# A change to a kernel

A Trainium2 kernel in raw Bass. Each change is traced through the code before it is run; then its result is given, and at the end why.

## The inputs

From the reference program:

~~~python
kernel_name = 'mk_vit_tower_d1_tok_img256_03ee64'
~~~

The reference program's inputs, by name, type and shape:

~~~text
x: float32 [4, 256, 56, 56]
L0_tok_w1: float32 [768, 256]
L0_tok_b1: float32 [768]
L0_tok_w2: float32 [256, 256]
L0_tok_b2: float32 [256]
L0_tok_pos_emb: float32 [7, 7]
L0_attn_qkv_w: float32 [256, 768]
L0_attn_qkv_b: float32 [768]
L0_attn_proj_w: float32 [256, 256]
L0_attn_proj_b: float32 [256]
L0_attn_rpb_table: float32 [127, 8]
L0_ffn_attention_mask: float32 [8, 1, 1, 4096]
L0_ffn_wr: float32 [256, 1]
L0_ffn_br: float32 [1]
L0_ffn_w1: float32 [256, 1024]
L0_ffn_b1: float32 [1024]
L0_ffn_w2: float32 [1024, 256]
L0_ffn_b2: float32 [256]
~~~

## The kernel

This version passes the check below. Parts that the changes do not touch are left out, as marked.

~~~python
from contextlib import ExitStack
import concourse.bass as bass
from concourse import mybir
ALU = mybir.AluOpType
# ... lines 5 to 10 stand in the diff
CT = C // 128
SIDE = 56
N = SIDE * SIDE
NH = 8
DH = C // NH
WS = 4
GROUP = SIDE // 2 * WS
UNIT = 2 * GROUP
UNITS = B * N // UNIT
HALFROW = SIDE // 2
CH = 448
CHUNKS = B * N // CH
PER_IMAGE = N // CH
QT = 112
NQ = CH // QT
G = 2
HG = NH // G
FIRST = 64
KT = 1 + (N - FIRST) // 128
SLOTS = 5
STACK = 3 * DH
HID = 4 * C
HT = HID // 128
KEEP = max(1, N // 2) - 1
# ... lines 35 to 37 left out
def view(dram, offset, dims):
    return bass.AP(dram.tensor, offset, dims)
ONE = 1
def start_counts(nc, sems, more=None):
    with nc.Block() as block:
        @block.vector
        def _(dve):
            for s in sems:
                dve.sem_inc(s, ONE)
            for s, uses in (more or {}).items():
                dve.sem_inc(s, uses)
def setup_tables(nc, d):
    with ExitStack() as ctx:
        sb = lambda n, s, t=F32: ctx.enter_context(nc.sbuf_tensor(n, s, t))
        sem = lambda n: ctx.enter_context(nc.semaphore(n))
# ... lines 53 to 63 left out
        def table(v, offset, dims):
# ... lines 65 to 125 left out
def window_attention(nc, d):
    with ExitStack() as ctx:
        sb = lambda n, s, t=F32: ctx.enter_context(nc.sbuf_tensor(n, s, t))
        ps = lambda n, s: ctx.enter_context(nc.psum_tensor(n, s, F32))
        sems = []
        def sem(name):
            sems.append(ctx.enter_context(nc.semaphore(name)))
            return sems[-1]
# ... lines 134 to 136 left out
        ident = sb("ident", [128, 128])
        ones = sb("ones", [GROUP, DH])
        tab = sb("tab", [GROUP, 2, CT, GROUP])
        tab_odd = sb("tab_odd", [GROUP, 2, CT, GROUP])
        xT = [sb(f"xT{i}", [128, CT, UNIT]) for i in range(2)]
# ... lines 142 to 153 left out
        consts_in, id_zero, id_set, ones_set, odd_in = (
            sem("consts_in"), sem("id_zero"), sem("id_set"), sem("ones_set"), sem("odd_in"))
# ... lines 156 to 168 left out
        def _(sp):
            sp.dma_start(w[:, :, :], d.w_tok.rearrange("(t p) n -> p t n", p=128)).then_inc(consts_in, 16)
            sp.dma_start(bias_col[:, :], d.b_tok[0:2 * C].rearrange("(t p) -> p t", p=128),
                         allow_slow_non_contiguous=True).then_inc(consts_in, 16)
# ... lines 173 to 183 left out
            def store(m, u):
                sp.wait_ge(normalized, ONE + 4 * m + 2 * u + 2)
                sp.dma_start(d.a1[2 * m + u], oT[u][:, :, :]).then_inc(o_out[u], 16)
            def load(m, u):
                sp.wait_ge(qkv_ready, ONE + JOBS * (2 * m + u + 1))
                sp.dma_start(xT[u][:, :, :], d.x[2 * m + u + 2]).then_inc(x_in[u], 16)
# ... lines 190 to 255 left out
            def turn(n, half):
                k = 2 * n + half
                pe.wait_ge(prob_ready, ONE + k + 1)
                pe.wait_ge(o_kept, ONE + k)
                for h in range(NH):
                    mm = nc.tensor.transpose(ps_t[0:GROUP, h // 4, (h % 4) * GROUP:(h % 4 + 1) * GROUP],
                                             prob[half][:, h, :], ident[0:GROUP, 0:GROUP])
                mm.then_inc(t_ready, 1)
# ... lines 264 to 395 left out
        sb = lambda n, s, t=F32: ctx.enter_context(nc.sbuf_tensor(n, s, t))
        ps = lambda n, s: ctx.enter_context(nc.psum_tensor(n, s, F32))
        sems = []
        def sem(name):
            sems.append(ctx.enter_context(nc.semaphore(name)))
            return sems[-1]
# ... lines 402 to 406 left out
        ident = sb("ident2", [128, 128])
# ... lines 408 to 415 left out
        xn = sb("xn", [QT, NQ, C])
        xnT = sb("xnT", [128, CT, CH])
        full = [sb(f"full{i}", [128, CH]) for i in range(2)]
        hi = [sb(f"hi{i}", [128, CH], F32R) for i in range(2)]
        lo = [sb(f"lo{i}", [128, CH], F32R) for i in range(2)]
        v = sb("v_rows", [QT, NQ, C])
        ps_h = ps("ps_h", [128, 2, 512])
        ps_x = ps("ps_x", [128, 2, 512])
        ps_q = ps("ps_q2", [128, 2, 512])
        ps_v = ps("ps_v", [128, 2, 512])
        consts_in, id_zero, id_set, half_set = sem("consts_in2"), sem("id_zero2"), sem("id_set2"), sem("half_set")
        a_in = [sem(f"a_in{i}") for i in range(2)]
        h_ready, h_kept, h_out = sem("h_ready"), sem("h_kept"), sem("h_out")
        stats_ready, mv_ready, veps_ready, rstd_ready, xn_ready = (
            sem("stats_ready"), sem("mv_ready"), sem("veps_ready"), sem("rstd_ready"), sem("xn_ready"))
        xT_ready, xT_kept, q_ready, full_ready, hi_ready, lo_ready, parts_out = (
            sem("xT_ready"), sem("xT_kept"), sem("q_ready"), sem("full_ready"), sem("hi_ready"), sem("lo_ready"),
            [sem(f"parts_out{i}") for i in range(2)])
# ... lines 434 to 447 left out
            def load(m, i):
                for u in range(2):
                    sp.dma_start(aT[i][:, u, :, :], d.a1[2 * m + u]).then_inc(a_in[i], 16)
# ... lines 451 to 501 left out
            def hidden(m, i):
                pe.wait_ge(a_in[i], ONE + 16 * (m - i) + 32)
                pe.wait_ge(h_kept, ONE + 2 * m)
                for r in range(NQ):
                    for c in range(CT):
                        mm = nc.tensor.matmul(ps_h[0:QT, r // 2, (r % 2) * C:(r % 2 + 1) * C],
                                              aT[i][:, r // 2, c, (r % 2) * QT:(r % 2 + 1) * QT], w_out[:, c, :],
                                              start=(c == 0), stop=(c == CT - 1))
                    if r % 2:
                        mm.then_inc(h_ready, 1)
            def turn(m):
                pe.wait_ge(xn_ready, ONE + NQ * (m + 1))
                pe.wait_ge(xT_kept, ONE + CT * m)
                for c in range(CT):
                    for r in range(NQ):
                        mm = nc.tensor.transpose(ps_x[:, c, r * QT:(r + 1) * QT], xn[:, r, c * 128:(c + 1) * 128],
                                                 ident[0:QT, 0:QT])
                    mm.then_inc(xT_ready, 1)
# ... lines 520 to 616 left out
BLK = 128
# ... lines 618 to 620 left out
TILE_BLOCK = [7 * s // 2 for s in range(PER_IMAGE)]
# ... lines 622 to 633 left out
        at = entries.index(e)
# ... lines 635 to 643 left out
    slots = [[(e, 0) for e in range(a, z)] for a, z in zip(begins, ends)]
    slots[-1] += [(e, 1) for e in range(SPILLS[-1])]
    return entries, slots
def full_attention(nc, d):
    with ExitStack() as ctx:
        sb = lambda n, s, t=F32: ctx.enter_context(nc.sbuf_tensor(n, s, t))
        ps = lambda n, s: ctx.enter_context(nc.psum_tensor(n, s, F32))
        sems = []
        def sem(name):
            sems.append(ctx.enter_context(nc.semaphore(name)))
            return sems[-1]
# ... lines 655 to 661 left out
        ident = sb("ident3", [128, 128])
        ident_r = sb("ident_r", [128, 128], F32R)
        ones = sb("ones3", [128, 2, DH])
# ... lines 665 to 678 left out
        id_zero, id_set, idr_set, ones_set, rows_set, tops_set = (
            sem("id_zero3"), sem("id_set3"), sem("idr_set"), sem("ones_set3"), sem("rows_set"), sem("tops_set"))
# ... lines 681 to 685 left out
        o_kept, den_kept, recip_done, out_ready = sem("o_kept3"), sem("den_kept"), sem("recip_done"), sem("out_ready")
        out_out = [sem(f"out_out{u}") for u in range(2)]
        HALVES = PER_IMAGE * PHASES
        TILES = HG * KT
# ... lines 690 to 695 left out
        entries, slots = max_entries()
# ... lines 697 to 715 left out
        FIRST_ROUND = 0
# ... lines 717 to 782 left out
            def store(x):
                sp.wait_ge(out_ready, ONE + x.h + 1)
                sp.dma_start(d.a2[G * PER_IMAGE * x.b + G * x.s + x.g], out[x.v][:, :]).then_inc(out_out[x.v], 16)
# ... lines 786 to 866 left out
        def _(pe):
# ... lines 868 to 885 left out
            def weigh(x, t):
# ... lines 887 to 891 left out
                for j in range(HG):
                    mm = nc.tensor.matmul(ps_o[j * DH:(j + 1) * DH, 0:CH], values[x.u][:, t, j * DH:(j + 1) * DH],
                                          prob[:, t % SLOTS, j, :], start=(t == 0), stop=(t == KT - 1))
                mm.then_inc(tile_used, 1)
            def total(x, k):
                if k == 0:
                    pe.wait_ge(den_kept, ONE + x.h)
                else:
                    pe.wait_ge(summed, ONE + x.h * ADDS_HALF + sum(ADDS[:k]))
                for j in range(HG):
                    moving = prob[:, 0, j, :] if k == 0 else tile_sum[(k - 1) % 2][:, j, :]
                    mm = nc.tensor.matmul(ps_d[j * DH:(j + 1) * DH, 0:CH], ones[:, int(k > 0), :], moving,
                                          start=(k == 0), stop=(k == SUMS))
                mm.then_inc(d_used, 1)
            def fill(y, e, next_phase):
# ... lines 907 to 910 left out
                if kind == "turn":
                    pair, = what
                    pe.wait_ge(shift_ready, ONE + 2 * PER_IMAGE * p + 2 * group + pair + 1)
                    base = TILE_BLOCK[group]
# ... lines 915 to 929 left out
                at = 4 * BLK if ahead else BLK * (r - TILE_BLOCK[group])
                rows = min(BLK, N - BLK * r)
# ... lines 932 to 935 left out
                mm = nc.tensor.matmul(o[:, 0:CH], tile[0:STACK, j, at:at + rows], keys[u][0:STACK, j, c * CH:(c + 1) * CH],
                                      start=True, stop=not corner, skip_group_check=corner)
                if corner:
                    mm = nc.tensor.matmul(o[:, CH - BLK:CH], corner_hi[:, j, :], ident_r[:, :],
# ... lines 940 to 953 left out
            def half(x):
                y = after(x)
                slot = [(e, n) for e, n in slots[y.s] if not (n and last_phase(y))] if x.has_next else []
                done = 0
# ... lines 958 to 983 left out
        def _(act):
# ... lines 985 to 988 left out
            def half(x):
                for t in range(KT):
                    at, k = keys_of(t)
# ... lines 992 to 1008 left out
        def _(dve):
            def take(y, e, next_phase):
# ... lines 1011 to 1020 left out
                rows = min(BLK, N - BLK * r)
# ... lines 1022 to 1041 left out
            def half(x):
                y = after(x)
                slot = [(e, n) for e, n in slots[y.s] if not (n and last_phase(y))] if x.has_next else []
                pieces = [scores * len(slot) // TILES for scores in RECIP_SCORES]
                for at in range(len(slot) + 1):
# ... lines 1047 to 1051 left out
                    if at < len(slot):
                        take(y, *slot[at])
            nc.vector.memset(tops[:, :, :, :], 0.0).then_inc(tops_set, 1)
            nc.vector.memset(shift[:, :, :, :], 0.0).then_inc(tops_set, 1)
            nc.vector.memset(ones[0:FIRST, 0, :], 1.0).then_inc(ones_set, 1)
            nc.vector.memset(ones[FIRST:128, 0, :], 0.0).then_inc(ones_set, 1)
            for u in range(2):
                nc.vector.memset(values[u][FIRST:128, 0, :], 0.0).then_inc(ones_set, 1)
            nc.vector.memset(prob[FIRST:128, 0, :, :], 0.0).then_inc(ones_set, 1)
            dve.wait_ge(tops_set, ONE + 2)
            for e in range(slots[0][-1][0] + 1):
                take(Half(FIRST_ROUND, 0), e, 0)
            halves(dve, half)
            end = HALVES - 1
# ... lines 1066 to 1079 stand in the diff
        sems = []
        def sem(name):
            sems.append(ctx.enter_context(nc.semaphore(name)))
            return sems[-1]
        w = sb("w_proj", [128, CT, C])
# ... lines 1085 to 1091 stand in the diff
        h1b = sb("h1_biased", [QT, NQ, C])
        h2 = [sb(f"h2{i}", [QT, NQ, C]) for i in range(2)]
        stats = sb("stats4", [QT, NQ, 6])
# ... lines 1095 to 1097 left out
        rstd = sb("rstd4", [QT, NQ])
        xn = [sb(f"xn4{i}", [QT, NQ, C]) for i in range(2)]
        base = [sb(f"base{i}", [QT, NQ, C]) for i in range(2)]
# ... lines 1101 to 1116 stand in the diff
            sp.dma_start(w[:, :, :], d.w_proj.rearrange("(t p) n -> p t n", p=128)).then_inc(consts_in, 16)
            sp.dma_start(bias[:, :, :], view(d.b_proj, 0, [[0, QT], [0, NQ], [1, C]])).then_inc(consts_in, 16)
            sp.dma_start(w_gate[:, :], view(d.w_gate, 0, [[0, QT], [1, C]])).then_inc(consts_in, 16)
            sp.dma_start(b_gate[:, :], view(d.b_gate, 0, [[0, QT], [1, 1]])).then_inc(consts_in, 16)
            def load(m, i):
                for g in range(G):
                    sp.dma_start(aT[i][:, g, :], d.a2[2 * m + g]).then_inc(a_in[i], 16)
# ... lines 1124 to 1130 stand in the diff
                for i in range(2):
                    m = 2 * m2 + i
                    sp.wait_ge(biased, ONE + m + 1)
                    sp.wait_ge(h_ready, ONE + 2 * m + 2)
                    load(m + 2, i)
                    store(m, i)
            store(CHUNKS - 2, 0)
# ... lines 1138 to 1154 stand in the diff
            def add_bias(m, i):
                pool.wait_ge(a_in[i], ONE + 24 * (m - i) + 48)
                pool.wait_ge(h_kept, ONE + 2 * m)
                nc.gpsimd.tensor_tensor(h1b[:, :, :], h1[i][:, :, :], bias[:, :, :], ALU.add).then_inc(biased, 1)
# ... lines 1159 to 1161 left out
            def add_base(m, i):
                pool.wait_ge(xn_ready, ONE + NQ * (m + 1))
                pool.wait_ge(base_out[i], ONE + 8 * (m - i))
                nc.gpsimd.tensor_tensor(base[i][:, :, :], h2[i][:, :, :], xn[i][:, :, :], ALU.add).then_inc(base_ready, 1)
            add_bias(0, 0)
            with pool.Fori(0, CHUNKS // 2 - 1) as m2:
                for i in range(2):
                    m = 2 * m2 + i
# ... lines 1170 to 1175 left out
            root(CHUNKS - 1)
            add_base(CHUNKS - 1, 1)
# ... lines 1178 to 1223 stand in the diff
                                            h1b[:, 2 * a:2 * a + 2, :].rearrange("p r c -> p (r c)"),
                                            ALU.add).then_inc(h_kept, 1)
                dve.wait_ge(h_kept, ONE + 2 * m + 2)
# ... lines 1227 to 1229 left out
                nc.vector.tensor_tensor(both[:, :, :], stats[:, :, 1:3], stats[:, :, 4:6], ALU.add).then_inc(mv_ready, 1)
                nc.vector.tensor_tensor(apart[:, :], stats[:, :, 1], stats[:, :, 4], ALU.subtract).then_inc(mv_ready, 1)
                dve.wait_ge(mv_ready, ONE + 5 * m + 2)
                nc.vector.tensor_scalar(mean[:, :], both[:, :, 0], 0.5, None, ALU.mult).then_inc(mv_ready, 1)
                nc.vector.tensor_scalar(within[:, :], both[:, :, 1], 1.0 / C, EPS, ALU.mult,
                                        ALU.add).then_inc(mv_ready, 1)
                nc.vector.scalar_tensor_tensor(out=between[:, :], in0=apart[:, :], scalar=0.25, in1=apart[:, :],
                                               op0=ALU.mult, op1=ALU.mult).then_inc(mv_ready, 1)
# ... lines 1238 to 1244 stand in the diff
                for r in range(NQ):
                    dve.wait_ge(xn_ready, ONE + NQ * m + r + 1)
                    nc.vector.tensor_tensor_reduce(product[:, r, :], xn[i][:, r, :], w_gate[:, :], 1.0, 0.0, ALU.mult,
                                                   ALU.add, dots[:, r:r + 1]).then_inc(dots_ready, 1)
                dve.wait_ge(dots_ready, ONE + NQ * (m + 1))
                nc.vector.tensor_scalar(gates, dots[:, :], b_gate[:, 0:1], None, ALU.add).then_inc(gate_ready, 1)
            flat = gate[:, :, :].rearrange("p b i -> p (b i)")
            with dve.Fori(0, CHUNKS // 2) as m2:
# ... lines 1253 to 1430 stand in the diff
    def scratch(name, shape, dt=F32):
        return nc.dram_tensor(name, shape, dt, kind="Internal").ap()
    d.win_bias = scratch("win_bias", [4, GROUP, GROUP])
    d.negs = scratch("negs", [28, 28])
    d.skew = scratch("skew", [NH * 128 * 257])
    d.corner = scratch("corner_parts", [G, 128, 2, HG, 128])
    d.a1 = scratch("window_out", [UNITS, 128, CT, UNIT])
    d.h1 = scratch("hidden1", [CHUNKS, QT, NQ, C])
    d.q = scratch("q_parts", [G, 2, 128, B * N])
    d.k = scratch("k_parts", [G, 2, 128, B * N])
# ... lines 1441 to 1448 stand in the diff
    full_attention(nc, d)
    gated_ffn(nc, d)
def kernel(**inputs):
# ... lines 1452 to 1455 left out
    def rolled(x, axis):
        k = WS // 2
        head, tail = np.split(x, [k], axis=axis)
        return np.concatenate([tail, head], axis=axis)
# ... lines 1460 to 1493 left out
~~~

## The check

Each version is built for the chip and then run in the instruction-level simulator with its race detector on. The run must end, and the outputs must be finite and agree with the reference within bounds. A version can fail by a data race, a semaphore race, a deadlock, NaN or inf, wrong values, a read of memory that it has not written, or a refusal by the build. The simulator fills memory that was never written with NaN and refuses most reads of bytes that still belong to an earlier tile.

## Change 1, to the kernel above

~~~diff
--- before.py
+++ after.py
@@ -5,6 +5,8 @@
 ACT = mybir.ActivationFunctionType
 AX = mybir.AxisListType
 F32 = mybir.dt.float32
+I32 = mybir.dt.int32
+U32 = mybir.dt.uint32
 F32R = mybir.dt.float32r
 B = 4
 C = 256
@@ -1066,14 +1068,22 @@
             keep_out(end, end % 2)
             for piece in range(RECIPS):
                 recip(end, piece)
+PAY = C + 2
+COEF, TOKEN = C, C + 1
+UT = 98
+UNIT_ROWS = NQ * UT
+FFN_UNITS = (KEEP + 1) // UNIT_ROWS
+TILES = N // QT
+DIGIT = 3
+STEPS = [max(0, 31 - DIGIT * (k + 1)) for k in range(-(-31 // DIGIT))]
 def gated_ffn(nc, d):
     with ExitStack() as outer:
         osb = lambda n, s, t=F32: outer.enter_context(nc.sbuf_tensor(n, s, t))
-        xnT = osb("xnT4", [128, CHUNKS, CT, CH])
-        gate = osb("gate", [QT, B, PER_IMAGE * NQ])
-        project_out(nc, d, xnT, gate)
-        ffn(nc, d, xnT, gate)
-def project_out(nc, d, xnT, gate):
+        pay = osb("pay", [QT, CHUNKS * NQ, PAY])
+        gate = osb("gate", [QT, B, TILES])
+        project_out(nc, d, pay, gate)
+        ffn(nc, d, pay, gate)
+def project_out(nc, d, pay, gate):
     with ExitStack() as ctx:
         sb = lambda n, s, t=F32: ctx.enter_context(nc.sbuf_tensor(n, s, t))
         ps = lambda n, s: ctx.enter_context(nc.psum_tensor(n, s, F32))
@@ -1085,7 +1095,6 @@
         bias = sb("bias_proj", [QT, NQ, C])
         w_gate = sb("w_gate", [QT, C])
         b_gate = sb("b_gate", [QT, 1])
-        ident = sb("ident4", [128, 128])
         minus_half = sb("minus_half4", [QT, NQ])
         aT = [sb(f"aT4{i}", [128, G, CH]) for i in range(2)]
         h1 = [sb(f"h1b{i}", [QT, NQ, C]) for i in range(2)]
@@ -1101,16 +1110,15 @@
         product = sb("product", [QT, NQ, C])
         dots = sb("dots", [QT, NQ])
         ps_h = ps("ps_h4", [128, 2, 512])
-        ps_x = ps("ps_x4", [128, 2, 512])
-        consts_in, id_zero, id_set, half_set = sem("consts_in4"), sem("id_zero4"), sem("id_set4"), sem("half_set4")
+        consts_in, half_set = sem("consts_in4"), sem("half_set4")
         a_in = [sem(f"a_in4{i}") for i in range(2)]
         biased, h_ready, h_kept = sem("biased"), sem("h_ready4"), sem("h_kept4")
         stats_ready, mv_ready, veps_ready, rstd_ready, xn_ready = (
             sem("stats_ready4"), sem("mv_ready4"), sem("veps_ready4"), sem("rstd_ready4"), sem("xn_ready4"))
-        xT_ready, xT_kept, base_ready = sem("xT_ready4"), sem("xT_kept4"), sem("base_ready")
+        base_ready, pay_kept = sem("base_ready"), sem("pay_kept")
         base_out = [sem(f"base_out{i}") for i in range(2)]
-        dots_ready, gate_ready, gate_out = sem("dots_ready"), sem("gate_ready"), sem("gate_out")
-        start_counts(nc, sems, {base_ready: 1, xT_ready: CT})
+        dots_ready, gate_ready = sem("dots_ready"), sem("gate_ready")
+        start_counts(nc, sems, {base_ready: 1, pay_kept: 1})
         block = ctx.enter_context(nc.Block())
         @block.sync
         def _(sp):
@@ -1124,7 +1132,7 @@
                 sp.dma_start(h1[i][:, :, :], d.h1[m]).then_inc(a_in[i], 16)
             def store(m, i):
                 sp.wait_ge(base_ready, ONE + m + 2)
-                sp.dma_start(d.base[m], base[i][:, :, :]).then_inc(base_out[i], 16)
+                sp.dma_start(d.out[m].rearrange("(i p) c -> p i c", p=QT), base[i][:, :, :]).then_inc(base_out[i], 16)
             load(0, 0)
             load(1, 1)
             with sp.Fori(0, CHUNKS // 2 - 1) as m2:
@@ -1138,17 +1146,8 @@
             store(CHUNKS - 1, 1)
             for i in range(2):
                 sp.wait_ge(base_out[i], ONE + 8 * CHUNKS)
-            sp.wait_ge(gate_ready, ONE + CHUNKS)
-            for b in range(B):
-                sp.dma_start(d.gate[b].rearrange("(i p) -> p i", p=QT), gate[:, b, :],
-                             allow_slow_non_contiguous=True).then_inc(gate_out, 16)
-            sp.wait_ge(gate_out, ONE + 16 * B)
         @block.gpsimd
         def _(pool):
-            nc.gpsimd.memset(ident[:, :], 0.0).then_inc(id_zero, 1)
-            pool.wait_ge(id_zero, ONE + 1)
-            nc.gpsimd.affine_select(out=ident[:, :], in_=ident[:, :], compare_op=ALU.not_equal, fill=1.0, base=0,
-                                    pattern=[[-1, 128]], channel_multiplier=1).then_inc(id_set, 1)
             nc.gpsimd.memset(minus_half[:, :], -0.5).then_inc(half_set, 1)
             pool.wait_ge(half_set, ONE + 1)
             pool.wait_ge(consts_in, ONE + 64)
@@ -1178,46 +1177,36 @@
         @block.tensor
         def _(pe):
             pe.wait_ge(consts_in, ONE + 64)
-            pe.wait_ge(id_set, ONE + 1)
-            def hidden(m, i):
+            def hidden(m, i, first=False):
                 pe.wait_ge(a_in[i], ONE + 24 * (m - i) + 48)
-                pe.wait_ge(h_kept, ONE + 2 * m)
                 for r in range(NQ):
+                    if r % 2 == 0 and not first:
+                        pe.wait_ge(h_kept, ONE + 2 * m - 1 + r // 2)
                     for c in range(CT):
                         mm = nc.tensor.matmul(ps_h[0:QT, r // 2, (r % 2) * C:(r % 2 + 1) * C],
                                               aT[i][:, c, r * QT:(r + 1) * QT], w[:, c, :],
                                               start=(c == 0), stop=(c == CT - 1))
                     if r % 2:
                         mm.then_inc(h_ready, 1)
-            def turn(m, i):
-                pe.wait_ge(xn_ready, ONE + NQ * (m + 1))
-                pe.wait_ge(xT_kept, ONE + CT * m)
-                for c in range(CT):
-                    for r in range(NQ):
-                        mm = nc.tensor.transpose(ps_x[:, c, r * QT:(r + 1) * QT], xn[i][:, r, c * 128:(c + 1) * 128],
-                                                 ident[0:QT, 0:QT])
-                    mm.then_inc(xT_ready, 1)
-            hidden(0, 0)
-            with pe.Fori(0, CHUNKS // 2 - 1) as m2:
-                hidden(2 * m2 + 1, 1)
-                turn(2 * m2, 0)
-                hidden(2 * m2 + 2, 0)
-                turn(2 * m2 + 1, 1)
-            hidden(CHUNKS - 1, 1)
-            turn(CHUNKS - 2, 0)
-            turn(CHUNKS - 1, 1)
+            hidden(0, 0, True)
+            hidden(1, 1)
+            with pe.Fori(1, CHUNKS // 2) as m2:
+                for i in range(2):
+                    hidden(2 * m2 + i, i)
         @block.scalar
         def _(act):
-            with act.Fori(0, CHUNKS) as m:
-                for c in range(CT):
-                    act.wait_ge(xT_ready, ONE + CT * (m + 1) + c + 1)
-                    nc.scalar.activation(xnT[:, m, c, :], ps_x[:, c, 0:CH], ACT.Copy).then_inc(xT_kept, 1)
+            with act.Fori(0, CHUNKS // 2) as m2:
+                for i in range(2):
+                    m = 2 * m2 + i
+                    act.wait_ge(xn_ready, ONE + NQ * (m + 1))
+                    nc.scalar.activation(pay[:, bass.ds(m * NQ, NQ), 0:C], xn[i][:, :, :], ACT.Copy).then_inc(pay_kept, 1)
         @block.vector
         def _(dve):
             dve.wait_ge(consts_in, ONE + 64)
             def norm(m, i, gates):
                 dve.wait_ge(biased, ONE + m + 1)
                 dve.wait_ge(base_ready, ONE + m)
+                dve.wait_ge(pay_kept, ONE + m)
                 for a in range(2):
                     dve.wait_ge(h_ready, ONE + 2 * m + a + 1)
                     nc.vector.tensor_tensor(h2[i][:, 2 * a:2 * a + 2, :].rearrange("p r c -> p (r c)"), ps_h[0:QT, a, :],
@@ -1238,7 +1227,6 @@
                 dve.wait_ge(mv_ready, ONE + 5 * (m + 1))
                 nc.vector.tensor_tensor(veps[:, :], within[:, :], between[:, :], ALU.add).then_inc(veps_ready, 1)
                 dve.wait_ge(rstd_ready, ONE + m + 1)
-                dve.wait_ge(xT_ready, ONE + CT * m)
                 for r in range(NQ):
                     nc.vector.tensor_scalar(xn[i][:, r, :], h2[i][:, r, :], mean[:, r:r + 1], rstd[:, r:r + 1],
                                             ALU.subtract, ALU.mult).then_inc(xn_ready, 1)
@@ -1253,178 +1241,311 @@
                 for i in range(2):
                     m = 2 * m2 + i
                     norm(m, i, flat[:, bass.ds(m * NQ, NQ)])
-def ffn(nc, d, xnT, gate):
+def ffn(nc, d, pay, gate):
     with ExitStack() as ctx:
         sb = lambda n, s, t=F32: ctx.enter_context(nc.sbuf_tensor(n, s, t))
         ps = lambda n, s: ctx.enter_context(nc.psum_tensor(n, s, F32))
-        sems = []
-        def sem(name):
-            sems.append(ctx.enter_context(nc.semaphore(name)))
-            return sems[-1]
-        TILES = N // QT
+        sem = lambda n: ctx.enter_context(nc.semaphore(n))
+        UNITS5 = B * FFN_UNITS
+        TALLY_STEP, FIRST_TRIAL, STEP_OPS = 3, 8, 6
+        SEARCH_STEP = FIRST_TRIAL + 3
+        SPARE_STEP = FIRST_TRIAL + STEP_OPS * len(STEPS) + 3
+        EQUAL_STEP, CHOSEN_STEP, LAST_STEP = SPARE_STEP + 1, SPARE_STEP + 6, SPARE_STEP + 16
+        WAYS = 1 << DIGIT
+        COLS = B * TILES
         w_up = sb("w_up", [128, CT, HID])
         w_down = sb("w_down", [128, HT, C])
         b_up = sb("b_up", [128, HT])
-        b_down = sb("b_down", [QT, C])
-        row = [sb(f"gate_row{i}", [QT, N]) for i in range(2)]
-        own = sb("own", [QT, TILES])
-        hits = sb("hits", [QT, 2, N], mybir.dt.bfloat16)
-        ties = sb("ties", [QT, 2, QT], mybir.dt.bfloat16)
-        count = sb("count", [QT, TILES, 4])
-        rank = sb("rank", [QT, TILES])
-        kept = sb("kept", [QT, TILES])
+        b_down = sb("b_down", [UT, 2, C])
+        ident = sb("ident5", [128, 128])
+        ones = sb("ones5", [QT, QT])
         earlier = sb("earlier", [QT, QT])
-        base = [sb(f"base5{i}", [QT, NQ, C]) for i in range(3)]
-        coefs = [sb(f"coefs{i}", [QT, TILES]) for i in range(2)]
-        hT = sb("hT", [128, HT, CH])
-        y = sb("y", [QT, NQ, C])
-        out = sb("out5", [QT, NQ, C])
+        tiles_before = sb("tiles_before", [COLS, B, TILES])
+        place = sb("place", [QT, B, TILES], I32)
+        digits = sb("digits", [QT, WAYS], I32)
+        table = sb("table", [QT, len(STEPS), WAYS], I32)
+        positive = sb("positive", [QT, COLS])
+        tally = sb("tally", [QT, B])
+        sign = sb("sign", [QT, B])
+        wanted = sb("wanted", [QT, B])
+        sized = sb("sized", [QT, B, TILES])
+        trial = sb("trial", [QT, B, WAYS], I32)
+        reached = sb("reached", [QT, B, WAYS, TILES])
+        counts = sb("counts", [QT, B, WAYS])
+        passed = sb("passed", [QT, B, WAYS])
+        found = sb("found", [QT, B, WAYS])
+        level = sb("level", [QT, B])
+        limit = sb("limit", [QT, B])
+        above = sb("above", [QT, B, TILES])
+        equal = sb("equal", [QT, B, TILES])
+        spare = sb("spare", [QT, B])
+        totals = [sb(f"totals{k}", [COLS, QT]) for k in range(2)]
+        fits = sb("fits", [QT, B, TILES])
+        chosen = sb("chosen", [QT, B, TILES])
+        local = sb("local", [QT, B, TILES])
+        left = sb("left", [QT, B, TILES])
+        moved = sb("moved", [QT, B, TILES])
+        slot = sb("slot", [QT, B, TILES])
+        slot_rows = sb("slot_rows", [QT, COLS], U32)
+        xs = [sb(f"xs{i}", [UT, NQ, PAY]) for i in range(3)]
+        xT = [sb(f"xT5{i}", [128, CT, UNIT_ROWS]) for i in range(2)]
+        hT = [sb(f"hT{i}", [128, HT, UNIT_ROWS]) for i in range(2)]
+        y = sb("y", [UT, NQ, C])
+        out = [sb(f"out5{i}", [UT, NQ, C]) for i in range(2)]
+        ps_x = ps("ps_x5", [128, 2, 512])
         ps_h = ps("ps_h5", [128, 4, 512])
-        ps_y = ps("ps_y", [128, 4, 512])
-        base_in = [sem(f"base_in{i}") for i in range(3)]
-        row_in = [sem(f"row_in{i}") for i in range(2)]
-        consts_in, h_ready, h_kept = sem("consts_in5"), sem("h_ready5"), sem("h_kept5")
-        y_ready, y_kept, out_ready, out_out = sem("y_ready"), sem("y_kept"), sem("out_ready5"), sem("out_out5")
-        tri_one, tri_set, zero_set = sem("tri_one"), sem("tri_set"), sem("zero_set5")
-        own_ready, counted, ranked, kept_ready, coefs_ready = (
-            sem("own_ready"), sem("counted"), sem("ranked"), sem("kept_ready"), sem("coefs_ready"))
-        start_counts(nc, sems)
+        ps_y = ps("ps_y", [128, 2, 512])
+        consts_in = sem("consts_in5")
+        id_zero, id_set, ones_set, tri_one, tri_set, span_one, span_cut, span_set, place_set, digits_set, tokens_set = (
+            sem("id_zero5"), sem("id_set5"), sem("ones_set5"), sem("tri_one"), sem("tri_set"), sem("span_one"),
+            sem("span_cut"), sem("span_set"), sem("place_set"), sem("digits_set"), sem("tokens_set"))
+        step, counted = sem("step"), sem("counted")
+        slots_ready = sem("slots_ready")
+        rows_in_slots = [sem(f"rows_in_slots{b}") for b in range(B)]
+        xs_in = [sem(f"xs_in{i}") for i in range(3)]
+        x_ready, x_kept, h_ready, h_kept, y_ready, y_kept, out_ready = (
+            sem("x_ready"), sem("x_kept"), sem("h_ready5"), sem("h_kept5"), sem("y_ready"), sem("y_kept"),
+            sem("out_ready5"))
+        out_out = [sem(f"out_out5{i}") for i in range(2)]
         block = ctx.enter_context(nc.Block())
-        OPS = 4 * TILES - 2
-        BUFFER = [j % 2 for j in range(PER_IMAGE - 1)] + [2]
-        USES = [BUFFER.count(i) for i in range(3)]
+        flat = "p b i -> p (b i)"
         @block.sync
         def _(sp):
-            sp.dma_start(row[0][:, :], view(d.gate, 0, [[0, QT], [1, N]])).then_inc(row_in[0], 16)
             sp.dma_start(w_up[:, :, :], d.w_up.rearrange("(t p) n -> p t n", p=128)).then_inc(consts_in, 16)
             sp.dma_start(w_down[:, :, :], d.w_down.rearrange("(t p) n -> p t n", p=128)).then_inc(consts_in, 16)
             sp.dma_start(b_up[:, :], d.b_up.rearrange("(t p) -> p t", p=128),
                          allow_slow_non_contiguous=True).then_inc(consts_in, 16)
-            sp.dma_start(b_down[:, :], view(d.b_down, 0, [[0, QT], [1, C]])).then_inc(consts_in, 16)
-            sp.dma_start(row[1][:, :], view(d.gate, N, [[0, QT], [1, N]])).then_inc(row_in[1], 16)
-            def load(m, i):
-                sp.dma_start(base[i][:, :, :], d.base[m]).then_inc(base_in[i], 16)
-            def store(m):
-                sp.wait_ge(out_ready, ONE + NQ * (m + 1))
-                sp.dma_start(d.out[m].rearrange("(i p) c -> p i c", p=QT), out[:, :, :]).then_inc(out_out, 16)
-            def image(b, last=False):
-                for j in range(PER_IMAGE):
-                    after = [k for k in range(j + 1, j + 1 + PER_IMAGE) if BUFFER[k % PER_IMAGE] == BUFFER[j]][0]
-                    store(PER_IMAGE * b + j)
-                    if after < PER_IMAGE or not last:
-                        load(PER_IMAGE * b + after, BUFFER[j])
-            for j, i in [(0, 0), (1, 1), (PER_IMAGE - 1, 2)]:
-                load(j, i)
-            for b in range(B):
-                if 2 <= b + 1 < B:
-                    sp.wait_ge(counted, ONE + OPS * b)
-                    sp.dma_start(row[(b + 1) % 2][:, :], view(d.gate, (b + 1) * N, [[0, QT], [1, N]])
-                                 ).then_inc(row_in[(b + 1) % 2], 16)
-                image(b, b == B - 1)
-            sp.wait_ge(out_out, ONE + 16 * CHUNKS)
+            sp.dma_start(b_down[:, :, :], view(d.b_down, 0, [[0, UT], [0, 2], [1, C]])).then_inc(consts_in, 16)
+            for u in range(UNITS5):
+                b, k = divmod(u, FFN_UNITS)
+                if k == 0:
+                    sp.wait_ge(rows_in_slots[b], 16 * TILES)
+                if u >= 3:
+                    sp.wait_ge(out_out[(u - 3) % 2], 16 * NQ * ((u - 3) // 2 + 1))
+                rows = d.slots[b * N + k * UNIT_ROWS:b * N + (k + 1) * UNIT_ROWS]
+                sp.dma_start(xs[u % 3][:, :, :], rows.rearrange("(r p) c -> p r c", p=UT)).then_inc(xs_in[u % 3], 16)
+            for i in range(2):
+                sp.wait_ge(out_out[i], 16 * NQ * (UNITS5 // 2))
         @block.gpsimd
         def _(pool):
+            nc.gpsimd.iota(digits[:, :], pattern=[[1, WAYS]], base=0, channel_multiplier=0).then_inc(digits_set, 1)
+            nc.gpsimd.memset(ones[:, :], 1.0).then_inc(ones_set, 1)
+            nc.gpsimd.iota(place[:, :, :], pattern=[[0, B], [QT, TILES]], base=0, channel_multiplier=1).then_inc(place_set, 1)
             nc.gpsimd.memset(earlier[:, :], 1.0).then_inc(tri_one, 1)
-            pool.wait_ge(tri_one, ONE + 1)
+            pool.wait_ge(tri_one, 1)
             nc.gpsimd.affine_select(out=earlier[:, :], in_=earlier[:, :], compare_op=ALU.is_gt, fill=0.0, base=0,
-                                    pattern=[[-1, QT]], channel_multiplier=1).then_inc(tri_set, 1)
+                                    pattern=[[1, QT]], channel_multiplier=-1).then_inc(tri_set, 1)
+            nc.gpsimd.memset(tiles_before[:, :, :], 1.0).then_inc(span_one, 1)
+            pool.wait_ge(span_one, 1)
+            nc.gpsimd.affine_select(out=tiles_before[:, :, :], in_=tiles_before[:, :, :], compare_op=ALU.is_ge, fill=0.0,
+                                    base=0, pattern=[[-TILES, B], [0, TILES]], channel_multiplier=1).then_inc(span_cut, 1)
+            pool.wait_ge(span_cut, 1)
+            nc.gpsimd.affine_select(out=tiles_before[:, :, :], in_=tiles_before[:, :, :], compare_op=ALU.is_gt, fill=0.0,
+                                    base=0, pattern=[[TILES, B], [1, TILES]], channel_multiplier=-1).then_inc(span_set, 1)
+            nc.gpsimd.iota(pay[:, :, TOKEN].bitcast(I32), pattern=[[QT, COLS]], base=0, channel_multiplier=1
+                           ).then_inc(tokens_set, 1)
+            nc.gpsimd.memset(ident[:, :], 0.0).then_inc(id_zero, 1)
+            pool.wait_ge(id_zero, 1)
+            nc.gpsimd.affine_select(out=ident[:, :], in_=ident[:, :], compare_op=ALU.not_equal, fill=1.0, base=0,
+                                    pattern=[[-1, 128]], channel_multiplier=1).then_inc(id_set, 1)
+            def scatter(b, i):
+                col = b * TILES + i
+                nc.gpsimd.indirect_dma_start(d.slots, bass.IndirectOffsetOnAxis(ap=slot_rows[:, col:col + 1], axis=0),
+                                             pay[:, col, :], None).then_inc(rows_in_slots[b], 16)
+            def add_rows(u):
+                pool.wait_ge(out_ready, NQ * (u + 1))
+                for r in range(NQ):
+                    nc.gpsimd.indirect_dma_start(
+                        d.out_rows, bass.IndirectOffsetOnAxis(ap=xs[u % 3][:, r, TOKEN:TOKEN + 1].bitcast(U32), axis=0),
+                        out[u % 2][:, r, :], None, compute_op=ALU.add).then_inc(out_out[u % 2], 16)
+            pool.wait_ge(tokens_set, 1)
+            pool.wait_ge(slots_ready, 2)
+            for i in range(TILES):
+                scatter(0, i)
+            for b in range(B):
+                for k in range(FFN_UNITS):
+                    if b + 1 < B:
+                        for i in range(k * TILES // FFN_UNITS, (k + 1) * TILES // FFN_UNITS):
+                            scatter(b + 1, i)
+                    u = b * FFN_UNITS + k
+                    if u > 0:
+                        add_rows(u - 1)
+            add_rows(UNITS5 - 1)
         @block.tensor
         def _(pe):
-            pe.wait_ge(consts_in, ONE + 64)
-            def up(m, t):
-                if t < 4:
-                    pe.wait_ge(h_kept, ONE + HT * m)
-                else:
-                    pe.wait_ge(h_kept, ONE + HT * m + t - 3)
+            pe.wait_ge(ones_set, 1)
+            def total(k, what):
+                nc.tensor.matmul(ps_y[0:QT, 0, 0:what.shape[-1]], ones[:, :], what, start=True, stop=True
+                                 ).then_inc(counted, 1)
+            pe.wait_ge(step, TALLY_STEP)
+            total(0, tally[:, :])
+            for k in range(len(STEPS)):
+                pe.wait_ge(step, SEARCH_STEP + STEP_OPS * k)
+                total(k, counts[:, :, :].rearrange("p b w -> p (b w)"))
+            pe.wait_ge(step, SPARE_STEP)
+            total(0, tally[:, :])
+            pe.wait_ge(tri_set, 1)
+            pe.wait_ge(span_set, 1)
+            for k, (mask, at) in enumerate(((equal, EQUAL_STEP), (chosen, CHOSEN_STEP))):
+                pe.wait_ge(step, at)
+                nc.tensor.matmul(ps_h[0:COLS, k, 0:QT], mask[:, :, :].rearrange(flat), ones[:, :],
+                                 start=True, stop=True).then_inc(counted, 1)
+                pe.wait_ge(step, at + 1)
+                nc.tensor.matmul(ps_h[0:QT, 2 + k, 0:COLS], earlier[:, :], mask[:, :, :].rearrange(flat),
+                                 start=True, stop=False)
+                nc.tensor.matmul(ps_h[0:QT, 2 + k, 0:COLS], totals[k][:, :], tiles_before[:, :, :].rearrange(flat),
+                                 start=False, stop=True).then_inc(counted, 1)
+            pe.wait_ge(step, LAST_STEP)
+            pe.wait_ge(id_set, 1)
+            pe.wait_ge(consts_in, 64)
+            def turn(u):
+                pe.wait_ge(xs_in[u % 3], 16 * (u // 3 + 1))
+                if u > 0:
+                    pe.wait_ge(x_kept, CT * u)
                 for c in range(CT):
-                    mm = nc.tensor.matmul(ps_h[:, t % 4, 0:CH], w_up[:, c, t * 128:(t + 1) * 128], xnT[:, m, c, :],
-                                          start=(c == 0), stop=(c == CT - 1))
-                mm.then_inc(h_ready, 1)
-            def down(m, r):
-                pe.wait_ge(h_kept, ONE + HT * (m + 1))
-                pe.wait_ge(y_kept, ONE + NQ * m)
+                    for r in range(NQ):
+                        mm = nc.tensor.transpose(ps_x[:, c, r * UT:(r + 1) * UT], xs[u % 3][:, r, c * 128:(c + 1) * 128],
+                                                 ident[0:UT, 0:UT])
+                    mm.then_inc(x_ready, 1)
+            def up(u):
+                pe.wait_ge(x_kept, CT * (u + 1))
                 for t in range(HT):
-                    mm = nc.tensor.matmul(ps_y[0:QT, r, 0:C], hT[:, t, r * QT:(r + 1) * QT], w_down[:, t, :],
-                                          start=(t == 0), stop=(t == HT - 1))
-                mm.then_inc(y_ready, 1)
-            with pe.Fori(0, CHUNKS) as m:
-                for t in range(HT):
-                    up(m, t)
+                    if HT * u + t >= 4:
+                        pe.wait_ge(h_kept, HT * u + t - 3)
+                    for c in range(CT):
+                        mm = nc.tensor.matmul(ps_h[:, t % 4, 0:UNIT_ROWS], w_up[:, c, t * 128:(t + 1) * 128],
+                                              xT[u % 2][:, c, :], start=(c == 0), stop=(c == CT - 1))
+                    mm.then_inc(h_ready, 1)
+            def down(u):
+                pe.wait_ge(h_kept, HT * (u + 1))
                 for r in range(NQ):
-                    down(m, r)
+                    if u > 0 and r % 2 == 0:
+                        pe.wait_ge(y_kept, 2 * (u - 1) + r // 2 + 1)
+                    for t in range(HT):
+                        mm = nc.tensor.matmul(ps_y[0:UT, r // 2, (r % 2) * C:(r % 2 + 1) * C],
+                                              hT[u % 2][:, t, r * UT:(r + 1) * UT], w_down[:, t, :],
+                                              start=(t == 0), stop=(t == HT - 1))
+                    if r % 2:
+                        mm.then_inc(y_ready, 1)
+            turn(0)
+            up(0)
+            turn(1)
+            for u in range(UNITS5):
+                if u + 1 < UNITS5:
+                    up(u + 1)
+                if u + 2 < UNITS5:
+                    turn(u + 2)
+                down(u)
         @block.scalar
         def _(act):
-            act.wait_ge(consts_in, ONE + 64)
-            with act.Fori(0, CHUNKS) as m:
-                act.wait_ge(y_ready, ONE + NQ * m)
+            act.wait_ge(consts_in, 64)
+            def keep_x(u):
+                if u > 1:
+                    act.wait_ge(h_ready, HT * (u - 1))
+                for c in range(CT):
+                    act.wait_ge(x_ready, CT * u + c + 1)
+                    nc.scalar.activation(xT[u % 2][:, c, :], ps_x[:, c, 0:UNIT_ROWS], ACT.Copy).then_inc(x_kept, 1)
+            def gelu(u):
+                if u > 1:
+                    act.wait_ge(y_ready, 2 * (u - 1))
                 for t in range(HT):
-                    act.wait_ge(h_ready, ONE + HT * m + t + 1)
-                    nc.scalar.activation(hT[:, t, :], ps_h[:, t % 4, 0:CH], ACT.Gelu_apprx_tanh,
+                    act.wait_ge(h_ready, HT * u + t + 1)
+                    nc.scalar.activation(hT[u % 2][:, t, :], ps_h[:, t % 4, 0:UNIT_ROWS], ACT.Gelu_apprx_tanh,
                                          bias=b_up[:, t:t + 1]).then_inc(h_kept, 1)
+            keep_x(0)
+            gelu(0)
+            keep_x(1)
+            for u in range(UNITS5):
+                if u + 1 < UNITS5:
+                    gelu(u + 1)
+                if u + 2 < UNITS5:
+                    keep_x(u + 2)
         @block.vector
         def _(dve):
-            def take_own(b):
-                nc.vector.tensor_copy(own[:, :], gate[:, b, :]).then_inc(own_ready, 1)
-                dve.wait_ge(own_ready, ONE + b + 1)
-                dve.wait_ge(row_in[b % 2], ONE + 16 * (b // 2 + 1))
-            def compare(b, i):
-                a, z = i * QT, (i + 1) * QT
-                mine = own[:, i:i + 1]
-                gates = row[b % 2]
-                def tally(lo, hi, op, slot):
-                    nc.vector.tensor_scalar(hits[:, i % 2, lo:hi], gates[:, lo:hi], mine, 0.0, op, ALU.add,
-                                            accum_out=count[:, i, slot:slot + 1]).then_inc(counted, 1)
-                if i > 1:
-                    dve.wait_ge(counted, ONE + OPS * b + 4 * (i - 1) - 1)
-                elif b > 0:
-                    dve.wait_ge(ranked, ONE + b)
-                if i > 0:
-                    tally(0, a, ALU.is_ge, 0)
-                if i < TILES - 1:
-                    tally(z, N, ALU.is_gt, 1)
-                tally(a, z, ALU.is_gt, 2)
-                nc.vector.scalar_tensor_tensor(out=ties[:, i % 2, :], in0=gates[:, a:z], scalar=mine,
-                                               in1=earlier[:, :], op0=ALU.is_equal, op1=ALU.mult,
-                                               accum_out=count[:, i, 3:4]).then_inc(counted, 1)
-            def settle(b):
-                dve.wait_ge(counted, ONE + OPS * (b + 1))
-                nc.vector.tensor_reduce(rank[:, :], count[:, :, :], AX.X, ALU.add).then_inc(ranked, 1)
-                dve.wait_ge(ranked, ONE + b + 1)
-                nc.vector.tensor_scalar(kept[:, :], rank[:, :], float(KEEP), None, ALU.is_lt).then_inc(kept_ready, 1)
-                dve.wait_ge(kept_ready, ONE + b + 1)
-                nc.vector.tensor_tensor(coefs[b % 2][:, :], own[:, :], kept[:, :], ALU.mult).then_inc(coefs_ready, 1)
-                dve.wait_ge(coefs_ready, ONE + b + 1)
-            def finish(b, j):
-                m, i = PER_IMAGE * b + j, BUFFER[j]
-                dve.wait_ge(base_in[i], ONE + 16 * (USES[i] * b + BUFFER[:j + 1].count(i)))
-                dve.wait_ge(out_out, ONE + 16 * m)
+            done = [0]
+            def then(ins):
+                done[0] += 1
+                ins.then_inc(step, 1)
+                dve.wait_ge(step, done[0])
+            def per_tile(x):
+                return x[:, :].unsqueeze(2).broadcast_to([QT, B, TILES])
+            dve.wait_ge(digits_set, 1)
+            for k, low in enumerate(STEPS):
+                ins = nc.vector.tensor_scalar(table[:, k, :], digits[:, :], low, None, ALU.logical_shift_left)
+            then(ins)
+            then(nc.vector.tensor_scalar(positive[:, :], gate[:, :, :].rearrange(flat), 0.0, None, ALU.is_ge))
+            then(nc.vector.tensor_reduce(tally[:, :], positive[:, :].rearrange("p (b i) -> p b i", b=B), AX.X, ALU.add))
+            assert done[0] == TALLY_STEP
+            dve.wait_ge(counted, 1)
+            then(nc.vector.tensor_scalar(sign[:, :], ps_y[0:QT, 0, 0:B], float(KEEP), None, ALU.is_ge))
+            then(nc.vector.tensor_scalar(wanted[:, :], sign[:, :], float(2 * KEEP - N - 1), float(N - KEEP + 1),
+                                         ALU.mult, ALU.add))
+            then(nc.vector.tensor_scalar(sign[:, :], sign[:, :], 2.0, -1.0, ALU.mult, ALU.add))
+            then(nc.vector.tensor_tensor(sized[:, :, :], gate[:, :, :], per_tile(sign), ALU.mult))
+            then(nc.vector.memset(level[:, :], 0.0))
+            for k in range(len(STEPS)):
+                then(nc.vector.tensor_tensor(trial[:, :, :], level[:, :].bitcast(I32).unsqueeze(2).broadcast_to([QT, B, WAYS]),
+                                             table[:, k, :].unsqueeze(1).broadcast_to([QT, B, WAYS]), ALU.bitwise_or))
+                then(nc.vector.tensor_tensor(reached[:, :, :, :],
+                                             sized[:, :, :].unsqueeze(2).broadcast_to([QT, B, WAYS, TILES]),
+                                             trial[:, :, :].bitcast(F32).unsqueeze(3).broadcast_to([QT, B, WAYS, TILES]),
+                                             ALU.is_ge))
+                then(nc.vector.tensor_reduce(counts[:, :, :], reached[:, :, :, :], AX.X, ALU.add))
+                assert done[0] == SEARCH_STEP + STEP_OPS * k
+                dve.wait_ge(counted, k + 2)
+                then(nc.vector.tensor_tensor(passed[:, :, :], ps_y[0:QT, 0, 0:B * WAYS].rearrange("p (b w) -> p b w", b=B),
+                                             wanted[:, :].unsqueeze(2).broadcast_to([QT, B, WAYS]), ALU.is_ge))
+                then(nc.vector.tensor_tensor(found[:, :, :], passed[:, :, :], trial[:, :, :].bitcast(F32), ALU.mult))
+                then(nc.vector.tensor_reduce(level[:, :], found[:, :, :], AX.X, ALU.max))
+            then(nc.vector.tensor_tensor(limit[:, :], level[:, :], sign[:, :], ALU.mult))
+            then(nc.vector.tensor_tensor(above[:, :, :], gate[:, :, :], per_tile(limit), ALU.is_gt))
+            then(nc.vector.tensor_reduce(tally[:, :], above[:, :, :], AX.X, ALU.add))
+            assert done[0] == SPARE_STEP
+            then(nc.vector.tensor_tensor(equal[:, :, :], gate[:, :, :], per_tile(limit), ALU.is_equal))
+            assert done[0] == EQUAL_STEP
+            dve.wait_ge(counted, len(STEPS) + 3)
+            then(nc.vector.tensor_copy(totals[0][:, :], ps_h[0:COLS, 0, 0:QT]))
+            then(nc.vector.tensor_scalar(spare[:, :], ps_y[0:QT, 0, 0:B], -1.0, float(KEEP), ALU.mult, ALU.add))
+            dve.wait_ge(counted, len(STEPS) + 4)
+            then(nc.vector.tensor_tensor(fits[:, :, :], ps_h[0:QT, 2, 0:COLS].rearrange("p (b i) -> p b i", b=B),
+                                         per_tile(spare), ALU.is_lt))
+            then(nc.vector.tensor_tensor(fits[:, :, :], fits[:, :, :], equal[:, :, :], ALU.mult))
+            then(nc.vector.tensor_tensor(chosen[:, :, :], fits[:, :, :], above[:, :, :], ALU.add))
+            assert done[0] == CHOSEN_STEP
+            dve.wait_ge(counted, len(STEPS) + 5)
+            then(nc.vector.tensor_copy(totals[1][:, :], ps_h[0:COLS, 1, 0:QT]))
+            then(nc.vector.tensor_tensor(pay[:, :, COEF], gate[:, :, :].rearrange(flat), chosen[:, :, :].rearrange(flat),
+                                         ALU.mult))
+            dve.wait_ge(place_set, 1)
+            then(nc.vector.tensor_copy(local[:, :, :], place[:, :, :]))
+            dve.wait_ge(counted, len(STEPS) + 6)
+            ranks = ps_h[0:QT, 3, 0:COLS].rearrange("p (b i) -> p b i", b=B)
+            then(nc.vector.tensor_tensor(left[:, :, :], local[:, :, :], ranks, ALU.subtract))
+            then(nc.vector.tensor_scalar(left[:, :, :], left[:, :, :], float(KEEP), None, ALU.add))
+            then(nc.vector.tensor_tensor(moved[:, :, :], ranks, left[:, :, :], ALU.subtract))
+            then(nc.vector.tensor_tensor(moved[:, :, :], moved[:, :, :], chosen[:, :, :], ALU.mult))
+            then(nc.vector.tensor_tensor(slot[:, :, :], left[:, :, :], moved[:, :, :], ALU.add))
+            for b in range(B):
+                ins = nc.vector.tensor_scalar(slot[:, b, :], slot[:, b, :], float(b * N), None, ALU.add)
+            then(ins)
+            assert done[0] == LAST_STEP - 1
+            nc.vector.tensor_copy(slot_rows[:, :], slot[:, :, :].rearrange(flat)).then_inc(slots_ready, 2)
+            then(nc.vector.memset(level[:, :], 0.0))
+            assert done[0] == LAST_STEP
+            dve.wait_ge(consts_in, 64)
+            for u in range(UNITS5):
+                if u > 0:
+                    dve.wait_ge(out_ready, NQ * u)
+                if u > 1:
+                    dve.wait_ge(out_out[u % 2], 16 * NQ * (u // 2))
+                for a in range(2):
+                    dve.wait_ge(y_ready, 2 * u + a + 1)
+                    nc.vector.tensor_tensor(y[:, 2 * a:2 * a + 2, :].rearrange("p r c -> p (r c)"), ps_y[0:UT, a, :],
+                                            b_down[:, :, :].rearrange("p r c -> p (r c)"), ALU.add).then_inc(y_kept, 1)
                 for r in range(NQ):
-                    dve.wait_ge(y_ready, ONE + NQ * m + r + 1)
-                    nc.vector.tensor_tensor(y[:, r, :], ps_y[0:QT, r, 0:C], b_down[:, :], ALU.add).then_inc(y_kept, 1)
-                for r in range(NQ):
-                    dve.wait_ge(y_kept, ONE + NQ * m + r + 1)
-                    nc.vector.scalar_tensor_tensor(out=out[:, r, :], in0=y[:, r, :],
-                                                   scalar=coefs[b % 2][:, j * NQ + r:j * NQ + r + 1],
-                                                   in1=base[i][:, r, :], op0=ALU.mult, op1=ALU.add
-                                                   ).then_inc(out_ready, 1)
-            nc.vector.memset(count[:, :, :], 0.0).then_inc(zero_set, 1)
-            dve.wait_ge(zero_set, ONE + 1)
-            dve.wait_ge(tri_set, ONE + 1)
-            dve.wait_ge(consts_in, ONE + 64)
-            take_own(0)
-            for i in range(TILES):
-                compare(0, i)
-            settle(0)
-            for b in range(B):
-                if b + 1 < B:
-                    take_own(b + 1)
-                for j in range(PER_IMAGE):
-                    if b + 1 < B:
-                        for i in range(j * NQ, (j + 1) * NQ):
-                            compare(b + 1, i)
-                    finish(b, j)
-                if b + 1 < B:
-                    settle(b + 1)
+                    dve.wait_ge(y_kept, 2 * u + r // 2 + 1)
+                    nc.vector.tensor_scalar(out[u % 2][:, r, :], y[:, r, :], xs[u % 3][:, r, COEF:COEF + 1], None,
+                                            ALU.mult).then_inc(out_ready, 1)
 class Dram:
     pass
 def vit_tower(nc, d):
@@ -1441,8 +1562,8 @@
     d.v = scratch("v_rows_dram", [CHUNKS, CH, C])
     d.v_rows = d.v.rearrange("(b k) n c -> b (k n) c", b=B)
     d.a2 = scratch("attention_out", [G * CHUNKS, 128, CH])
-    d.base = scratch("base_rows", [CHUNKS, QT, NQ, C])
-    d.gate = scratch("gate_rows", [B, N])
+    d.slots = scratch("rows_by_slot", [B * N, PAY])
+    d.out_rows = d.out.rearrange("m n c -> (m n) c")
     setup_tables(nc, d)
     window_attention(nc, d)
     project_qkv(nc, d)
~~~

### Trace

1. Hunks in order.
   - Header: adds I32 and U32.
   - Constants: PAY=258, COEF=256, TOKEN=257, UT=98, UNIT_ROWS=392, FFN_UNITS=1568//392=4, TILES=28, STEPS=28,25,…,1,0 (11 entries). `pay` [112,112,258] replaces xnT.
   - project_out: ident, ps_x, turn and the gate store go. Base rows go to `d.out`. `pay_kept` starts with an extra 1. PE waits per bank. ACT copies xn into pay.
   - ffn: rewritten as threshold search, ranks, scatter to `d.slots`, 16 units of 392 rows, and an accumulating scatter into `d.out_rows`.
   - Scratch: slots replaces base and gate.

2. Space. Outer: 112·258·4=115,584, plus 448, is 116,032 bytes. The ffn total:
   - weights and biases 18,464
   - ident, ones, earlier, tiles_before, place 2,304
   - digits, table, positive, tally, sign, wanted 880
   - sized, trial, reached, counts, passed, found 4,544
   - level, limit, above, equal, spare 944
   - totals 896; the six of fits to slot 2,688; slot_rows 448
   - xs 12,384; xT 6,272; hT 25,088; y 4,096; out 8,192

   That is 87,200, and 203,232 with the outer pair. The Trainium skill's "SBUF — State Buffer" gives about 208 KiB usable (212,992), so it fits with over 9 KiB left. PSUM: ps_x 2, ps_h 4, ps_y 2, which is exactly 8 banks.

3. project_out, PE. Does `ONE + 2 * m - 1 + r // 2` free the bank? Bank a of chunk m-1 is read by the DVE add numbered 2(m-1)+a+1 = 2m-1+a. For m=1, a=0 the value is 2; for m=27, a=1 it is 55 against 1+54. It matches. The loop over m2=1..13 gives chunks 2..27, and a_in asks ONE+48·m2+48, three DMAs per load.

4. Who protects xn now that `dve.wait_ge(xT_ready, ...)` is gone? `dve.wait_ge(pay_kept, ONE + m)` with initial value 2 asks for m-1 copies, so chunk m-2 is kept, the last user of xn[i]. Pool's read is held by base_ready in the same way. ACT waits xn_ready ONE+4(m+1), all four rows. It needs nothing DVE withholds, so there is no cycle. SP still waits both base_out at ONE+224, so every base row is in `d.out` before the block ends. The removed id_set and gate_out waits go together with their increments.

5. The pay copy's last count is waited on by nobody; DMA reads pay in the next block. Block exit must separate the two. The code of the block exit is not printed. The ffn scatter also comes only after the whole search (93 DVE steps). No printed line shows a breach.

6. Step counts. table 1, positive 2, tally 3 = TALLY_STEP. sign, wanted, sign, sized, level: 4..8. Trial 9, reached 10, counts 11 = SEARCH_STEP; three more make 14. The middle trip k=5 has counts at 41 = 11+30. After 11 trips 74; limit, above, tally 77 = SPARE_STEP. equal 78. totals0 79, spare 80, fits 81 and 82, chosen 83 = 77+6. totals1 84, coef 85, local 86, left 87 and 88, moved 89 and 90, slot 91, offsets 92, memset 93 = LAST_STEP. All asserts hold. `counted`: 1, then 2..12, 13 spare, 14 and 15 for equal, 16 and 17 for chosen. DVE waits k+2, 14, 15, 16, 17. PE's `at + 1` (79, 84) follows the copy to totals[k].

7. PSUM in the search. Each total overwrites ps_y bank 0; DVE's previous read finished steps earlier. During steps 79 to 80 PE writes ps_h bank 2 and DVE reads ps_y bank 0: different banks. After LAST_STEP all reads are done, so the unit matmuls may reuse the banks.

8. Is the search right? KEEP=1567. For sign=1, wanted = -3+1570 = 1567. For sign 0 it is 1570 = N-KEEP+1, which on negated gates finds the same order statistic. Trials are level OR digit<<low. The last shift 0 overlaps bits 1 and 2, and the OR keeps them, so the maximum passing trial still gains bit 0. The first trial's largest is 0x70000000, finite. The bitwise OR has I32 operands, raw by the skill's "DVE: scalar operands, raw-bit mode, write accounting and state across instructions". The shift's immediate must be encoded as raw bits; that encoding by the builder is not visible. Products of 0/1 and a trial are exact, so is_equal against limit hits the gate value.

9. Ranks. earlier[p,q]=1 for q-p>0, so the matmul counts p<q. tiles_before[c,(b,i)]=1 for 28b ≤ c < 28b+i. The sum is the rank in token order, token = col·112+p. Ties go to the earliest, as in the old count. Chosen slots are 0..1566; the rest are local-rank+1567, so 1567..3135: a permutation. Units cover 1568 slots; slot 1567 has coefficient gate·0 and adds zero. All integers stay below 2^24.

10. Operand legality. `reached` has three free dims, as do both inputs after broadcasting, within three 3-D patterns. No DVE instruction takes two PSUM inputs. Pool touches no PSUM. Accumulating DMAs are issued from gpsimd. TOKEN's integer bits travel without a cast and never reach the transpose, which covers 0:256.

11. Uncounted DVE writes: table slices 0..9 and slot rows b=0..2 carry no increment; only the last does. Could a reader see them early? VectorE is strict FIFO and the following reader waits for the last write's completion, so they are behind it. `then_inc(slots_ready, 2)` meets `wait_ge(slots_ready, 2)`; the value is unusual, but the count agrees.

12. Scatters. Pool waits tokens_set and slots_ready; COEF was awaited at step 85. SP waits rows_in_slots[b] ≥ 448, all 28 DMAs, before reading image b. Image b+1's scatters land in other rows. Indirect adds: tokens are unique, so concurrent adds hit distinct rows of out, and the duplicate and accumulate warnings of "DMA: Bandwidth & Descriptors" do not apply. A detector taking indirect targets as the whole tensor would object; nothing printed shows that.

13. Unit pipeline. xs[u%3]: load 3 waits out_out[0] ≥ 64, unit 0's four adds; load 5 waits 128 there. Unit 2's adds cannot fill unit 0's count, since DVE waits 64 before writing out[0] again. ps_x: x_kept ≥ 2u. xT: h_ready ≥ 8(u-1). ps_h: h_kept ≥ 8u+t-3. hT: y_ready ≥ 2(u-1). ps_y: y_kept ≥ 2(u-1)+a+1. y: out_ready ≥ 4u. All match the last user. Totals at the end: 64·8=512 each.

14. Deadlock? PE iteration u=2 does up(3), turn(4), down(2). turn(4) needs image 1's last scatters, issued by Pool before add_rows(2) and after add_rows(1), which needs only down(1), already issued. Load 4 needs unit 1's adds, same source. In general turn(u+2) needs down(u-1) only. gelu(2) needs down(0), issued before up(2). No cycle.

15. Weighing. No race, miscount or space fault was found. The riskiest new access is the accumulating indirect write into `d.out_rows`; it is closed by the base_out waits, unique tokens, and `pool.wait_ge(out_ready, NQ * (u + 1))`. Remaining doubt is in the shift immediate and in how the detector sees indirect targets. The forecast is that it passes.

Verdict before the run: it passes the check (chance of passing: 80 in 100).

### Result

The version passed the check. It also gave the right result on a Trainium2 chip.

## Why change 1 passed

A near version failed with a data race:

~~~text
RaceCondition: Single-core race (core 0)
WRITE(y) without proper synchronization with prior op READ(y) which is DVE instruction #8517, but this WRITE is only synchronized with DVE instructions through #8516.
Prior Instruction I-49503 : DVE TensorScalarPtr wait:S[y_kept]>=27 out=[dt.float32@out51_set:[[1024, 98], [1, 256]]] in=[dt.float32@y_set:[[1024, 98], [1, 256]], dt.float32@xs1_set+256:[[1032, 98], [1, 1]]] op0=AluOpType.mult reverse0=False op1=AluOpType.bypass reverse1=False apply_transpose=False is_tensor_scalar_addr=False is_scalar_tensor_tensor=False is_tensor_tensor_scan=False negate_second_output=False  update:S[out_ready5]++1
[cut]
~~~

From that version to this one:

~~~diff
--- before.py
+++ after.py
@@ -1535,4 +1535,6 @@
             dve.wait_ge(consts_in, 64)
             for u in range(UNITS5):
+                if u > 0:
+                    dve.wait_ge(out_ready, NQ * u)
                 if u > 1:
                     dve.wait_ge(out_out[u % 2], 16 * NQ * (u // 2))
~~~

The easiest break is the single `y` buffer. Each unit's adds into `y` overwrite rows that the previous unit's four multiplies read, and `y_kept` counts only the writes. `dve.wait_ge(out_ready, NQ * u)` orders those reads first.

The near version lacks only that wait. Its message names a read with `wait:S[y_kept]>=27`, `out51_set` and `xs1_set+256`. From `2 * u + r // 2 + 1` and 13 % 3 = 1 this is unit 13, r = 0, so the unnamed write is the first add of unit 14. The last count of its own instructions that DVE awaited is `y_kept` 28, which covers unit 13's second add, very likely #8516, and not the multiply #8517.

Earlier units were ordered by a roundabout chain: `down(u)` follows `turn(u + 2)`, whose load waits for unit u-1's output adds, and those wait for its `out_ready`. `if u + 2 < UNITS5:` ends this at u = 14. The `out_out` wait there asks 448, which covers unit 12 only.

The rule is the message's: the checker demands a completed synchronization even between two instructions of one DVE queue. The near version on a chip: not run.

The trace in hindsight. The forecast was right. Step 13 decided it with "y: out_ready ≥ 4u", though step 15 ranked the output scatter as riskiest and no step followed the tail at unit 14, where the wait is indispensable. One false number is in step 5: "only after the whole search (93 DVE steps)". Pool waits for `slots_ready`, incremented by the copy after step 92; step 93 is the later memset and gates none of image 0's scatters into `d.slots`. The space sum (203,232 bytes), the other step counts and the semaphore totals recount correctly.

Step 5 rested on the unprinted block exit, step 8 on the shift immediate's encoding, and step 12 on the detector's view of indirect targets. The simulator pass settles these for the checker; the right result on the chip supports the immediate's encoding there.

To carry over. When a pipelined loop reuses a single buffer on one engine, check that a completed count covers its previous readers, and repeat the check in the last trips, where guards such as `if u + 2 < UNITS5:` drop the instructions that carried an indirect ordering.
